# A change to a kernel

A Trainium2 kernel in Tile for eight cores. Each change is traced through the code before it is run; then its result is given, and at the end why.

## The inputs

From the reference program:

~~~python
kernel_name = 'mk_xattn_seq_d2_seqx_r4_de43a6'
~~~

The reference program's inputs, by name, type and shape, before any split over the cores:

~~~text
x: bfloat16 [16, 128, 256]
ctx_768: bfloat16 [16, 128, 192]
L0_xattn_ln1_w: bfloat16 [256]
L0_xattn_ln1_b: bfloat16 [256]
L0_xattn_ln2_w: bfloat16 [192]
L0_xattn_ln2_b: bfloat16 [192]
L0_xattn_ln3_w: bfloat16 [256]
L0_xattn_ln3_b: bfloat16 [256]
L0_xattn_Wq: bfloat16 [256, 256]
L0_xattn_Wkv: bfloat16 [192, 512]
L0_xattn_Wproj: bfloat16 [256, 256]
L0_xattn_bproj: bfloat16 [256]
L0_xattn_W1: bfloat16 [256, 1024]
L0_xattn_b1: bfloat16 [1024]
L0_xattn_W2: bfloat16 [1024, 256]
L0_xattn_b2: bfloat16 [256]
L1_xattn_norm_w: bfloat16 [256]
L1_xattn_wq: bfloat16 [256, 256]
L1_xattn_wkv: bfloat16 [192, 512]
L1_xattn_wout: bfloat16 [256, 256]
~~~

## The kernel

This version passes the check below. Lines that stand in the diff are not repeated here, as marked.

~~~python
import numpy as np
import ml_dtypes
import concourse.tile as tile
import concourse.bass as bass
from concourse import mybir
from concourse.replica_groups import PhysicalAddress, logical_to_physical_core_id
from concourse.kernels.custom_comms.operand import get_peer_info
BF = mybir.dt.bfloat16
F32 = mybir.dt.float32
ACT = mybir.ActivationFunctionType
OP = mybir.AluOpType
AX = mybir.AxisListType
CORES = ("core_a", "core_b", "hbm")
def input_shard_spec():
    return {"x": (CORES, None, None), "ctx_768": (CORES, None, None)}
def _consts():
    p = np.arange(128)
    eye = np.eye(128)
    blk = (p[:, None] // 16 == p[None, :] // 16)
    bf = np.zeros((128, 768), np.float32)
    bf[:, 0:128] = -eye
    bf[:, 128:256] = blk
    bf[:, 256:384] = 1.0
    bf[:, 512:640] = eye
    inv = 1.0 / 10000.0 ** (np.arange(0, 16, 2, dtype=np.float32) / 16)
    d = p % 16
    fr = inv[d % 8][:, None] * np.arange(128, dtype=np.float32)[None, :]
    f32 = np.zeros((128, 258), np.float32)
    f32[:, 0:128] = np.cos(fr)
    f32[:, 128:256] = np.sin(fr) * np.where(d < 8, -1.0, 1.0)[:, None]
    mk = np.stack([(p // 16) % 2 == 0, (p // 16) % 2 == 1], 1).astype(np.float32)
    ind = np.zeros((8, 8, 128), np.float32)
    ind[np.arange(8), np.arange(8), :] = 1.0
    ind4 = np.zeros((4, 2, 128), np.float32)
    ind4[np.arange(4), np.arange(4) % 2, :] = 1.0
    b = ml_dtypes.bfloat16
    return bf.astype(b), f32, np.concatenate([eye, mk], 1).astype(b), ind.reshape(8, 1024).astype(b), ind4.reshape(4, 256).astype(b)
LIMIT = 1e20
SH = 34
def kernel(tc, ins, outs):
    nc = tc.nc
    out = outs[0]
    T, V, S, G = nc.tensor, nc.vector, nc.scalar, nc.gpsimd
    ET = mybir.EngineType
    cbf_np, cf_np, id_np, ind_np, ind4_np = _consts()
    cbf_d = nc.inline_tensor(cbf_np, name="cbf")
    cf_d = nc.inline_tensor(cf_np, name="cf32")
    id_d = nc.inline_tensor(id_np, name="idm")
    ind_d = nc.inline_tensor(ind_np, name="ind8")
    ind4_d = nc.inline_tensor(ind4_np, name="ind4")
    with (
        tc.sbuf_pool(name="w", bufs=1) as wp,
        tc.sbuf_pool(name="a", bufs=1) as ap,
        tc.sbuf_pool(name="r", bufs=2) as rp,
        tc.psum_pool(name="ps", bufs=1) as pp,
    ):
        x = [wp.tile([128, 256], BF, name=f"x{b}") for b in range(2)]
        y = [wp.tile([128, 192], BF, name=f"y{b}") for b in range(2)]
        cbf = wp.tile([128, 768], BF, name="cbf")
        cf = wp.tile([128, 258], F32, name="cf")
        idm = wp.tile([128, 130], BF, name="idm")
        mk = wp.tile([128, 2], F32, name="mk")
        ind = wp.tile([8, 8, 128], BF, name="ind")
        ind4 = wp.tile([4, 2, 128], BF, name="ind4")
        wq0 = wp.tile([128, 2, 256], BF, name="wq0")
        wkv0 = wp.tile([96, 2, 512], BF, name="wkv0")
        wp0 = wp.tile([128, 2, 256], BF, name="wp0")
        w1 = wp.tile([128, 2, 1024], BF, name="w1")
        w2 = wp.tile([128, 8, 256], BF, name="w2")
# ... lines 70 to 132 stand in the diff
        C = range(2)
        mv = [ap.tile([128, 2, 2], F32, name=f"mv{b}") for b in B]
        rs = [ap.tile([128, 2], F32, name=f"rs{b}") for b in B]
        xh = [ap.tile([128, 256], BF, name=f"xh{b}") for b in B]
        yh = [ap.tile([128, 192], BF, name=f"yh{b}") for b in B]
        xnT = [ap.tile([128, 2, 128], BF, name=f"xnT{b}") for b in B]
        ynT = [ap.tile([96, 2, 128], BF, name=f"ynT{b}") for b in B]
# ... lines 140 to 256 stand in the diff
                    mx = rp.tile([128, 4, 4], BF, name="mx")
                    for g in range(4):
                        gs = slice(32 * g, 32 * g + 32)
                        s1 = big([128, 4, 128])
                        for c in C:
# ... lines 262 to 363 stand in the diff
                for c in C:
# ... lines 365 to 431 stand in the diff
        T.matmul(cnt_ps[0:1, :], lhsT=cbf[:, 256:257], rhs=good[:], start=True, stop=True)
        cnt = ap.tile([1, 1], F32, name="cnt")
        V.tensor_reduce(out=cnt[:], in_=cnt_ps[0:1, :], axis=AX.X, op=OP.add)
        cnti = ap.tile([1, 1], mybir.dt.int32, name="cnti")
# ... lines 436 to 442 stand in the diff
            for arm in tc.SwitchCoreId([ET.Pool]):
                me = arm.logical % 8
                rank_pa = lambda r: PhysicalAddress.from_phys(logical_to_physical_core_id(arm.logical - me + r, arm.node_id_4), node_id=arm.node_id_4)
                if me == 0:
                    total = 0
                    for r in range(1, 8):
                        src = rank_pa(r)
                        total += bin(get_peer_info(src, arm.pa).peer_dma_mask).count("1")
                    cc.wait_entry_barrier(synchronizes=[every[:]])
                    cc.wait_inc(recv, total, acquire=[every[:]])
                else:
                    peer = get_peer_info(arm.pa, rank_pa(0))
                    cc.remote_dma(every[:, me, :], mine[:].rearrange("p b c -> p (b c)"), remote_sem=recv, pid=peer.peer_pid, routing_id=peer.peer_routing_id, dma_engine_mask=peer.peer_dma_mask)
        pid = nc.sync.partition_id()
        ov = out.rearrange("(r b) p c -> b p r c", b=2)
        nc.sync.dma_start(out=out[0:2].rearrange("b p c -> p b c"), in_=mine[:], cond=pid == 0)
        for b in range(2):
            nc.sync.dma_start(out=ov[b][:, 1:], in_=every[:].rearrange("p r (b c) -> p b r c", b=2)[:, b, 1:], cond=pid == 0)
~~~

## The check

Each version is built for the chip and then run in the instruction-level simulator with its race detector on. The run must end, and the outputs must be finite and agree with the reference within bounds. A version can fail by a data race, a semaphore race, a deadlock, NaN or inf, wrong values, a read of memory that it has not written, or a refusal by the build. The simulator fills memory that was never written with NaN and refuses most reads of bytes that still belong to an earlier tile. Tile gives a tile its slot at its first write; tiles of one tag take their slots in the order in which the code first writes them, while other ready work may be reordered; a deadlock over slots is found when the kernel is built.

## Change 1, to the kernel above

~~~diff
--- before.py
+++ after.py
@@ -70,63 +70,69 @@
         wq1 = wp.tile([128, 2, 256], BF, name="wq1")
         wkv1 = wp.tile([96, 2, 512], BF, name="wkv1")
         wo1 = wp.tile([128, 2, 256], BF, name="wo1")
-        va = wp.tile([8, 128], BF, name="va")
+        va = [wp.tile([4, 128], BF, name=f"va{i}") for i in range(2)]
         vb = wp.tile([6, 128], BF, name="vb")
         b1r = wp.tile([8, 128], BF, name="b1r")
         b4r = wp.tile([4, 128], BF, name="b4r")
         bpr = wp.tile([1, 256], BF, name="bpr")
         one = wp.tile([1, 128], BF, name="one")
-        cva = wp.tile([128, 8], F32, name="cva")
+        cva = [wp.tile([128, 4], F32, name=f"cva{i}") for i in range(2)]
         cvb = wp.tile([128, 6], F32, name="cvb")
-        S.preload_act_table_set('natural_log_exp_and_others')
-        V.memset(va[:], 0.0)
-        V.memset(one[:], 1.0)
         eps5 = wp.tile([128, 1], F32, name="eps5")
         csh = wp.tile([128, 1], F32, name="csh")
         mhalf = wp.tile([128, 1], F32, name="mhalf")
-        V.memset(mhalf[:], -0.5)
-        V.memset(eps5[:], 1e-5)
-        V.memset(csh[:], 0.5 * SH * float(np.log(2.0)))
+        VX0 = [ap.tile([128, 16, 17], BF, name=f"VX0{b}") for b in range(2)]
+        VX1 = [ap.tile([128, 16, 17], BF, name=f"VX1{b}") for b in range(2)]
         L = "L0_xattn_"
         r2 = lambda n, p: ins[n].rearrange("(r p) -> r p", p=p)
+        V.memset(va[1][:], 0.0)
         nc.sync.dma_start(out=x[0][:], in_=ins["x"][0])
-        nc.scalar.dma_start(out=y[0][:], in_=ins["ctx_768"][0])
-        nc.gpsimd.dma_start(out=idm[:], in_=id_d[:])
-        nc.sync.dma_start(out=va[0:2, :], in_=r2(L + "ln1_w", 128))
-        nc.scalar.dma_start(out=wq0[:], in_=ins[L + "Wq"].rearrange("(c p) n -> p c n", p=128))
-        nc.gpsimd.dma_start(out=va[4:6, 0:96], in_=r2(L + "ln2_w", 96))
-        nc.sync.dma_start(out=va[2:4, :], in_=r2(L + "ln1_b", 128))
-        nc.gpsimd.dma_start(out=va[6:8, 0:96], in_=r2(L + "ln2_b", 96))
+        nc.sync.dma_start(out=y[0][:], in_=ins["ctx_768"][0])
+        nc.scalar.dma_start(out=idm[:], in_=id_d[:])
+        nc.scalar.dma_start(out=va[0][0:2, :], in_=r2(L + "ln1_w", 128))
+        nc.scalar.dma_start(out=va[0][2:4, :], in_=r2(L + "ln1_b", 128))
+        S.preload_act_table_set('natural_log_exp_and_others')
+        nc.gpsimd.dma_start(out=va[1][0:2, 0:96], in_=r2(L + "ln2_w", 96))
+        nc.gpsimd.dma_start(out=va[1][2:4, 0:96], in_=r2(L + "ln2_b", 96))
+        nc.sync.dma_start(out=wq0[:], in_=ins[L + "Wq"].rearrange("(c p) n -> p c n", p=128))
         nc.sync.dma_start(out=wkv0[:], in_=ins[L + "Wkv"].rearrange("(c p) n -> p c n", p=96))
         nc.sync.dma_start(out=x[1][:], in_=ins["x"][1])
         nc.sync.dma_start(out=y[1][:], in_=ins["ctx_768"][1])
-        nc.gpsimd.dma_start(out=bpr[:], in_=ins[L + "bproj"].rearrange("(a n) -> a n", a=1))
         nc.sync.dma_start(out=wkv1[:], in_=ins["L1_xattn_wkv"].rearrange("(c p) n -> p c n", p=96))
         nc.sync.dma_start(out=wp0[:], in_=ins[L + "Wproj"].rearrange("(c p) n -> p c n", p=128))
+        nc.sync.dma_start(out=cf[:], in_=cf_d[:])
+        nc.sync.dma_start(out=cbf[:], in_=cbf_d[:])
+        nc.gpsimd.dma_start(out=bpr[:], in_=ins[L + "bproj"].rearrange("(a n) -> a n", a=1))
+        nc.gpsimd.dma_start(out=vb[0:2, :], in_=r2(L + "ln3_w", 128))
+        nc.gpsimd.dma_start(out=vb[2:4, :], in_=r2(L + "ln3_b", 128))
+        nc.gpsimd.dma_start(out=vb[4:6, :], in_=r2("L1_xattn_norm_w", 128))
         nc.gpsimd.dma_start(out=b4r[0:2, :], in_=r2(L + "bproj", 128))
         nc.gpsimd.dma_start(out=b4r[2:4, :], in_=r2(L + "b2", 128))
         nc.gpsimd.dma_start(out=ind4[:], in_=ind4_d[:].rearrange("p (a b) -> p a b", b=128))
-        nc.gpsimd.dma_start(out=vb[0:2, :], in_=r2(L + "ln3_w", 128))
-        nc.gpsimd.dma_start(out=vb[2:4, :], in_=r2(L + "ln3_b", 128))
-        nc.gpsimd.dma_start(out=vb[4:6, :], in_=r2("L1_xattn_norm_w", 128))
         nc.gpsimd.dma_start(out=b1r[:], in_=r2(L + "b1", 128))
         nc.gpsimd.dma_start(out=ind[:], in_=ind_d[:].rearrange("p (a b) -> p a b", b=128))
-        nc.sync.dma_start(out=cf[:], in_=cf_d[:])
-        nc.sync.dma_start(out=cbf[:], in_=cbf_d[:])
         nc.sync.dma_start(out=w1[:], in_=ins[L + "W1"].rearrange("(c p) n -> p c n", p=128))
         nc.sync.dma_start(out=w2[:], in_=ins[L + "W2"].rearrange("(c p) n -> p c n", p=128))
         nc.sync.dma_start(out=wq1[:], in_=ins["L1_xattn_wq"].rearrange("(c p) n -> p c n", p=128))
         nc.sync.dma_start(out=wo1[:], in_=ins["L1_xattn_wout"].rearrange("(c p) n -> p c n", p=128))
+        for b in range(2):
+            V.memset(VX0[b][:], 1.0)
+            V.memset(VX1[b][:], 1.0)
+        V.memset(one[:], 1.0)
+        V.memset(mhalf[:], -0.5)
+        V.memset(eps5[:], 1e-5)
+        V.memset(csh[:], 0.5 * SH * float(np.log(2.0)))
         ident = idm[:, 0:128]
         nident = cbf[:, 0:128]
         blk = cbf[:, 128:256]
         ones = cbf[:, 256:384]
-        V.tensor_copy(out=mk[:], in_=idm[:, 128:130])
         mask = [mk[:, 0:1], mk[:, 1:2]]
         def misc(shape, dt=F32):
-            return pp.tile(shape, dt, name="misc", tag="misc", bufs=3)
+            return pp.tile(shape, dt, name="misc", tag="misc", bufs=2)
         def big(shape, dt=F32):
             return pp.tile(shape, dt, name="s", tag="s", bufs=4)
+        def kbank(shape, dt=F32):
+            return pp.tile(shape, dt, name="k", tag="k", bufs=1)
         def mm(o, l, r, st, sp):
             T.matmul(o, lhsT=l, rhs=r, start=st, stop=sp, skip_group_check=True)
         B = range(2)
@@ -140,117 +146,171 @@
         yT = ap.tile([96, 2, 256], BF, name="yT")
         QT0 = [ap.tile([128, 2, 128], BF, name=f"QT0{b}") for b in B]
         KM0 = [ap.tile([128, 2, 2, 128], BF, name=f"KM0{b}") for b in B]
-        VX0 = [ap.tile([128, 16, 17], BF, name=f"VX0{b}") for b in B]
-        VX1 = [ap.tile([128, 16, 17], BF, name=f"VX1{b}") for b in B]
-        for b in B:
-            G.memset(VX0[b][:], 1.0)
-            G.memset(VX1[b][:], 1.0)
-        def affine(dst, ps, cv, wi, bi, n):
-            V.tensor_scalar(out=dst[:, 0, :], in0=ps[0:n, 0, :], scalar1=cv[0:n, wi:wi + 1], scalar2=cv[0:n, bi:bi + 1], op0=OP.mult, op1=OP.add)
-            S.activation(out=dst[:, 1, :], in_=ps[0:n, 1, :], func=ACT.Identity, scale=cv[0:n, wi + 1:wi + 2], bias=cv[0:n, bi + 1:bi + 2])
-        def prep_a(b):
-            for i, src in enumerate((x[b], y[b])):
-                st = rp.tile([128, 6], F32, name="st")
-                V.bn_stats(out=st[:], in_=src[:])
-                V.bn_aggr(out=mv[b][:, i, :], in_=st[:])
-                S.activation(out=rs[b][:, i:i + 1], in_=mv[b][:, i, 1:2], func=ACT.Ln, bias=eps5[:], scale=1.0)
-                S.activation(out=rs[b][:, i:i + 1], in_=rs[b][:, i:i + 1], func=ACT.Exp, scale=-0.5)
-            for i, (src, dst) in enumerate(((x[b], xh[b]), (y[b], yh[b]))):
-                V.tensor_scalar(out=dst[:], in0=src[:], scalar1=mv[b][:, i, 0:1], scalar2=rs[b][:, i:i + 1], op0=OP.subtract, op1=OP.mult)
-        def prep_b(b):
-            xt_ps = misc([128, 2, 128], BF)
-            for c in C:
-                T.transpose(xt_ps[:, c, :], xh[b][:, c * 128:(c + 1) * 128], ident)
-            yt_ps = misc([128, 2, 128], BF)
-            for c in C:
-                T.transpose(yt_ps[0:96, c, :], yh[b][:, c * 96:(c + 1) * 96], ident)
-            affine(xnT[b], xt_ps, cva, 0, 2, 128)
-            affine(ynT[b], yt_ps, cva, 4, 6, 96)
-        def prep_c(b):
-            q_ps = big([128, 2, 128])
-            for co in C:
-                for ci in C:
-                    mm(q_ps[:, co, :], wq0[:, ci, co * 128:(co + 1) * 128], xnT[b][:, ci, :], ci == 0, ci == 1)
-            S.copy(out=QT0[b][:], in_=q_ps[:])
-            k_ps = big([128, 2, 128])
-            for co in C:
-                for ci in C:
-                    mm(k_ps[:, co, :], wkv0[:, ci, co * 128:(co + 1) * 128], ynT[b][:, ci, :], ci == 0, ci == 1)
-            V.tensor_scalar(out=KM0[b][:, 0], in0=k_ps[:], scalar1=mask[0], scalar2=None, op0=OP.mult)
-            S.activation(out=KM0[b][:, 1], in_=k_ps[:], func=ACT.Copy, scale=mask[1])
-            v_ps = misc([128, 256])
-            for ci in C:
-                mm(v_ps[:], ynT[b][:, ci, :], wkv0[:, ci, 256:512], ci == 0, ci == 1)
-            V.tensor_copy(out=VX0[b][:, :, 0:16], in_=v_ps[:].rearrange("p (h d) -> p h d", d=16))
-        prep_a(0)
-        va_ps = misc([128, 8], BF)
-        T.transpose(va_ps[:], va[:], idm[0:8, 0:8])
-        V.tensor_copy(out=cva[:], in_=va_ps[:])
-        prep_b(0)
-        prep_c(0)
-        prep_a(1)
-        prep_b(1)
-        prep_c(1)
         wqs = ap.tile([128, 2, 256], BF, name="wqs")
         wqP = ap.tile([128, 2, 256], BF, name="wqP")
         wkP = ap.tile([96, 2, 256], BF, name="wkP")
         h4 = lambda a: a.rearrange("p c (h e d) -> p c h e d", e=2, d=8)
         KM1 = [ap.tile([128, 2, 2, 128], BF, name=f"KM1{b}") for b in B]
-        cosT = cf[:, 0:128].unsqueeze(1)
-        sinT = cf[:, 128:256].unsqueeze(1)
-        def later_a():
-            vb_ps = misc([128, 6], BF)
-            T.transpose(vb_ps[:], vb[:], idm[0:6, 0:6])
-            V.tensor_copy(out=cvb[:], in_=vb_ps[:])
-            yr_ps = misc([128, 2, 256], BF)
-            for b in B:
-                for c in C:
-                    T.transpose(yr_ps[0:96, c, b * 128:(b + 1) * 128], y[b][:, c * 96:(c + 1) * 96], ident)
-            V.tensor_copy(out=yT[:], in_=yr_ps[0:96])
-            for e in C:
-                G.tensor_copy(out=h4(wkP[:])[:, :, :, e, :], in_=h4(wkv1[:, :, 0:256])[:, :, :, 1 - e, :])
+        cosT = cf[:, 0:128].unsqueeze(1).to_broadcast([128, 2, 128])
+        sinT = cf[:, 128:256].unsqueeze(1).to_broadcast([128, 2, 128])
+        mine = ap.tile([128, 2, 256], BF, name='mine')
+        flags = ap.tile([128, 4], F32, name='flags')
+        def affine(dst, ps, cv, wi, bi, n, both):
+            V.tensor_scalar(out=dst[:, 0, :], in0=ps[0:n, 0, :], scalar1=cv[0:n, wi:wi + 1], scalar2=cv[0:n, bi:bi + 1], op0=OP.mult, op1=OP.add)
+            if both:
+                V.tensor_scalar(out=dst[:, 1, :], in0=ps[0:n, 1, :], scalar1=cv[0:n, wi + 1:wi + 2], scalar2=cv[0:n, bi + 1:bi + 2], op0=OP.mult, op1=OP.add)
+            else:
+                S.activation(out=dst[:, 1, :], in_=ps[0:n, 1, :], func=ACT.Identity, scale=cv[0:n, wi + 1:wi + 2], bias=cv[0:n, bi + 1:bi + 2])
+        def stats(b):
+            for i, src in enumerate((x[b], y[b])):
+                st = rp.tile([128, 6], F32, name="st")
+                V.bn_stats(out=st[:], in_=src[:])
+                V.bn_aggr(out=mv[b][:, i, :], in_=st[:])
+        def rstd(b):
+            S.activation(out=rs[b][:], in_=mv[b][:, :, 1], func=ACT.Ln, bias=eps5[:], scale=1.0)
+            S.activation(out=rs[b][:], in_=rs[b][:], func=ACT.Exp, scale=-0.5)
+        def hat(b):
+            for i, (src, dst) in enumerate(((x[b], xh[b]), (y[b], yh[b]))):
+                V.tensor_scalar(out=dst[:], in0=src[:], scalar1=mv[b][:, i, 0:1], scalar2=rs[b][:, i:i + 1], op0=OP.subtract, op1=OP.mult)
+        def cols(i):
+            ps = misc([128, 4], BF)
+            T.transpose(ps[:], va[i][:], idm[0:4, 0:4])
+            V.tensor_copy(out=cva[i][:], in_=ps[:])
+        def xT_t(b):
+            ps = misc([128, 2, 128], BF)
+            for c in C:
+                T.transpose(ps[:, c, :], xh[b][:, c * 128:(c + 1) * 128], ident)
+            return ps
+        def yT_t(b):
+            ps = misc([128, 2, 128], BF)
+            for c in C:
+                T.transpose(ps[0:96, c, :], yh[b][:, c * 96:(c + 1) * 96], ident)
+            return ps
+        def qproj(b, ps):
+            for co in C:
+                for ci in C:
+                    mm(ps[:, co, :], wq0[:, ci, co * 128:(co + 1) * 128], xnT[b][:, ci, :], ci == 0, ci == 1)
+        def kproj(b, ps):
+            for co in C:
+                for ci in C:
+                    mm(ps[:, co, :], wkv0[:, ci, co * 128:(co + 1) * 128], ynT[b][:, ci, :], ci == 0, ci == 1)
+        def vproj(b, ps):
+            for ci in C:
+                mm(ps[:], ynT[b][:, ci, :], wkv0[:, ci, 256:512], ci == 0, ci == 1)
+        def kmask(b, ps):
+            V.tensor_scalar(out=KM0[b][:, 0], in0=ps[:], scalar1=mask[0], scalar2=None, op0=OP.mult)
+            S.activation(out=KM0[b][:, 1], in_=ps[:], func=ACT.Copy, scale=mask[1])
+        def vx(dst, ps):
+            V.tensor_copy(out=dst[:, :, 0:16], in_=ps[:].rearrange("p (h d) -> p h d", d=16))
+        KQ = [{} for b in B]
+        def k1_mm(b):
+            o = KQ[b]
+            bs = slice(b * 128, (b + 1) * 128)
+            o["u"] = kbank([128, 2, 2, 128])
+            for e, w in enumerate((wkv1, wkP)):
+                for co in C:
+                    for ci in C:
+                        mm(o["u"][:, e, co, :], w[:, ci, co * 128:(co + 1) * 128], yT[:, ci, bs], ci == 0, ci == 1)
+        def k1_sq(b):
+            o = KQ[b]
+            o["sq"] = rp.tile([128, 2, 128], BF, name="sq")
+            S.activation(out=o["sq"][:], in_=o["u"][:, 0], func=ACT.Square)
+        def k1_t1(b):
+            o = KQ[b]
+            o["t1"] = rp.tile([128, 2, 128], BF, name="t1")
+            V.tensor_tensor(out=o["t1"][:], in0=o["u"][:, 0], in1=cosT, op=OP.mult)
+        def k1_t2(b):
+            o = KQ[b]
+            o["t2"] = rp.tile([128, 2, 128], BF, name="t2")
+            V.tensor_tensor(out=o["t2"][:], in0=o["u"][:, 1], in1=sinT, op=OP.mult)
+        def k1_add(b):
+            o = KQ[b]
+            o["t"] = rp.tile([128, 2, 128], BF, name="t")
+            G.tensor_tensor(out=o["t"][:], in0=o["t1"][:], in1=o["t2"][:], op=OP.add)
+        def k1_ss(b):
+            o = KQ[b]
+            o["ss"] = kbank([128, 2, 128])
+            mm(o["ss"][:], blk, o["sq"][:], True, True)
+        def k1_max(b):
+            o = KQ[b]
+            o["sc"] = rp.tile([128, 2, 128], F32, name="sc")
+            V.tensor_scalar(out=o["sc"][:], in0=o["ss"][:], scalar1=1e-24, scalar2=None, op0=OP.max)
+        def k1_norm(b):
+            o = KQ[b]
+            S.activation(out=o["sc"][:], in_=o["sc"][:], func=ACT.Ln, scale=float(2.0 ** SH))
+            o["l"] = rp.tile([128, 2, 128], BF, name="lk")
+            S.activation(out=o["l"][:], in_=o["sc"][:], func=ACT.Exp, scale=-0.5, bias=csh[:])
+        def k1_mask(b):
+            o = KQ[b]
+            G.tensor_tensor(out=o["t"][:], in0=o["t"][:], in1=o["l"][:], op=OP.mult)
+            for j in C:
+                G.tensor_scalar(out=KM1[b][:, j], in0=o["t"][:], scalar1=mask[j], scalar2=None, op0=OP.mult)
+        def v1(b):
+            ps = misc([128, 256])
+            for ci in C:
+                mm(ps[:], yT[:, ci, b * 128:(b + 1) * 128], wkv1[:, ci, 256:512], ci == 0, ci == 1)
+            vx(VX1[b], ps)
+        def cols_b():
+            ps = misc([128, 6], BF)
+            T.transpose(ps[:], vb[:], idm[0:6, 0:6])
+            V.tensor_copy(out=cvb[:], in_=ps[:])
         def fold_q():
             for c in C:
                 G.tensor_scalar(out=wqs[:, c, :], in0=wq1[:, c, :], scalar1=cvb[:, 4 + c:5 + c], scalar2=None, op0=OP.mult)
             for e in C:
                 G.tensor_copy(out=h4(wqP[:])[:, :, :, e, :], in_=h4(wqs[:])[:, :, :, 1 - e, :])
-        def v1(b):
-            v_ps = misc([128, 256])
-            for ci in C:
-                mm(v_ps[:], yT[:, ci, b * 128:(b + 1) * 128], wkv1[:, ci, 256:512], ci == 0, ci == 1)
-            V.tensor_copy(out=VX1[b][:, :, 0:16], in_=v_ps[:].rearrange("p (h d) -> p h d", d=16))
-        def k1(b):
-            bs = slice(b * 128, (b + 1) * 128)
-            u = misc([128, 2, 128])
-            uP = misc([128, 2, 128])
-            for t, w in ((u, wkv1), (uP, wkP)):
-                for co in C:
-                    for ci in C:
-                        mm(t[:, co, :], w[:, ci, co * 128:(co + 1) * 128], yT[:, ci, bs], ci == 0, ci == 1)
-            sq = rp.tile([128, 2, 128], BF, name="sq")
-            S.activation(out=sq[:], in_=u[:], func=ACT.Square)
-            t1 = rp.tile([128, 2, 128], BF, name="t1")
-            t2 = rp.tile([128, 2, 128], BF, name="t2")
-            V.tensor_tensor(out=t1[:], in0=u[:], in1=cosT.to_broadcast([128, 2, 128]), op=OP.mult)
-            V.tensor_tensor(out=t2[:], in0=uP[:], in1=sinT.to_broadcast([128, 2, 128]), op=OP.mult)
-            G.tensor_tensor(out=t1[:], in0=t1[:], in1=t2[:], op=OP.add)
-            ss = misc([128, 2, 128])
-            mm(ss[:], blk, sq[:], True, True)
-            sc = rp.tile([128, 2, 128], F32, name="sc")
-            V.tensor_scalar(out=sc[:], in0=ss[:], scalar1=1e-24, scalar2=None, op0=OP.max)
-            S.activation(out=sc[:], in_=sc[:], func=ACT.Ln, scale=float(2.0 ** SH))
-            l = rp.tile([128, 2, 128], BF, name="l")
-            S.activation(out=l[:], in_=sc[:], func=ACT.Exp, scale=-0.5, bias=csh[:])
-            for j in C:
-                V.scalar_tensor_tensor(out=KM1[b][:, j], in0=t1[:], scalar=mask[j], in1=l[:], op0=OP.mult, op1=OP.mult)
-        mine = ap.tile([128, 2, 256], BF, name='mine')
-        flags = ap.tile([128, 4], F32, name='flags')
         class Batch:
             pass
+        def prep():
+            stats(0)
+            rstd(0)
+            V.tensor_copy(out=mk[:], in_=idm[:, 128:130])
+            cols(0)
+            hat(0)
+            xt0 = xT_t(0)
+            affine(xnT[0], xt0, cva[0], 0, 2, 128, False)
+            cols(1)
+            yt0 = yT_t(0)
+            yr = kbank([128, 2, 256], BF)
+            for b in B:
+                for c in C:
+                    T.transpose(yr[0:96, c, b * 128:(b + 1) * 128], y[b][:, c * 96:(c + 1) * 96], ident)
+            affine(ynT[0], yt0, cva[1], 0, 2, 96, False)
+            q0 = big([128, 2, 128])
+            qproj(0, q0)
+            S.copy(out=QT0[0][:], in_=q0[:])
+            k0 = big([128, 2, 128])
+            kproj(0, k0)
+            stats(1)
+            rstd(1)
+            kmask(0, k0)
+            S.copy(out=yT[:], in_=yr[0:96])
+            v0 = misc([128, 256])
+            vproj(0, v0)
+            hat(1)
+            vx(VX0[0], v0)
+            for e in C:
+                G.tensor_copy(out=h4(wkP[:])[:, :, :, e, :], in_=h4(wkv1[:, :, 0:256])[:, :, :, 1 - e, :])
+        def prep1():
+            xt1 = xT_t(1)
+            affine(xnT[1], xt1, cva[0], 0, 2, 128, True)
+            yt1 = yT_t(1)
+            affine(ynT[1], yt1, cva[1], 0, 2, 96, True)
+            q1 = kbank([128, 2, 128])
+            qproj(1, q1)
+            V.tensor_copy(out=QT0[1][:], in_=q1[:])
+            k1 = misc([128, 2, 128])
+            kproj(1, k1)
+            kmask(1, k1)
+        def prep2():
+            v1_ = misc([128, 256])
+            vproj(1, v1_)
+            vx(VX0[1], v1_)
         def layers(safe):
+            first = not safe
             accT = pp.tile([128, 2, 2, 128], F32, name="accT", tag="accT", bufs=1)
             st = [Batch() for b in B]
-            def scores(b, QT, KM, scale):
+            def scores(b, QT, KM):
                 o = st[b]
                 mx = None
                 if safe:
@@ -262,102 +322,116 @@
                             for j in C:
                                 mm(s1[:, 2 * c + j, :], QT[gs, c, :], KM[gs, j, c, :], True, True)
                         V.tensor_reduce(out=mx[:, g, :], in_=s1[:], axis=AX.X, op=OP.max)
-                o.PT = []
-                tiles = [big([128, 4, 128]) for g in range(4)]
+                o.S = [big([128, 4, 128]) for g in range(4)]
                 for c in C:
                     for j in C:
                         for g in range(4):
                             gs = slice(32 * g, 32 * g + 32)
                             i = 2 * c + j
-                            mm(tiles[g][:, i, :], KM[gs, j, c, :], QT[gs, c, :], True, not safe)
+                            mm(o.S[g][:, i, :], KM[gs, j, c, :], QT[gs, c, :], True, not safe)
                             if safe:
-                                mm(tiles[g][:, i, :], mx[:, g, i:i + 1].to_broadcast([128, 128]), nident, False, True)
-                for g in range(4):
+                                mm(o.S[g][:, i, :], mx[:, g, i:i + 1].to_broadcast([128, 128]), nident, False, True)
+                o.PT = []
+            def exps(b, scale, gs):
+                o = st[b]
+                for g in gs:
                     pt = rp.tile([128, 4, 128], BF, name="pt", tag="pt", bufs=8)
-                    S.activation(out=pt[:], in_=tiles[g][:], func=ACT.Exp, scale=scale)
+                    S.activation(out=pt[:], in_=o.S[g][:], func=ACT.Exp, scale=scale)
                     o.PT.append(pt)
-            def pv(b, VX, fl):
-                o = st[b]
-                o_ps = misc([128, 16, 17])
+            def pv(b, VX):
+                o = st[b]
+                o.o = misc([128, 16, 17])
                 for g in range(4):
                     for c in C:
                         for j in C:
                             h = 8 * c + 2 * g + j
-                            mm(o_ps[:, h, :], o.PT[g][:, 2 * c + j, :], VX[:, h, :], True, True)
+                            mm(o.o[:, h, :], o.PT[g][:, 2 * c + j, :], VX[:, h, :], True, True)
+            def onorm(b, fl):
+                o = st[b]
                 rc = rp.tile([128, 16], F32, name="rc")
-                V.reciprocal(out=rc[:], in_=o_ps[:, :, 16])
-                on = rp.tile([128, 256], BF, name="on")
-                V.tensor_tensor(out=on[:].rearrange("p (h d) -> p h d", d=16), in0=o_ps[:, :, 0:16], in1=rc[:].unsqueeze(2).to_broadcast([128, 16, 16]), op=OP.mult)
+                V.reciprocal(out=rc[:], in_=o.o[:, :, 16])
+                o.on = rp.tile([128, 256], BF, name="on")
+                V.tensor_tensor(out=o.on[:].rearrange("p (h d) -> p h d", d=16), in0=o.o[:, :, 0:16], in1=rc[:].unsqueeze(2).to_broadcast([128, 16, 16]), op=OP.mult)
                 if not safe:
                     jk = rp.tile([128, 16], F32, name="jk")
-                    V.scalar_tensor_tensor(out=jk[:], in0=rc[:], scalar=1.0, in1=o_ps[:, :, 16], op0=OP.mult, op1=OP.max, accum_out=fl)
+                    V.scalar_tensor_tensor(out=jk[:], in0=rc[:], scalar=1.0, in1=o.o[:, :, 16], op0=OP.mult, op1=OP.max, accum_out=fl)
+            def otr(b):
+                o = st[b]
                 ot_ps = misc([128, 2, 128], BF)
                 for c in C:
-                    T.transpose(ot_ps[:, c, :], on[:, c * 128:(c + 1) * 128], ident)
+                    T.transpose(ot_ps[:, c, :], o.on[:, c * 128:(c + 1) * 128], ident)
                 o.OT = rp.tile([128, 2, 128], BF, name="OT")
                 V.tensor_copy(out=o.OT[:], in_=ot_ps[:])
             def proj(b):
                 o = st[b]
-                acc = misc([128, 256])
-                mm(acc[:], ident, x[b][:], True, False)
-                mm(acc[:], one[:], bpr[:], False, False)
-                for c in C:
-                    mm(acc[:], o.OT[:, c, :], wp0[:, c, :], False, c == 1)
-                o.acc = acc
-            def projT(b):
-                o = st[b]
+                o.acc = misc([128, 256])
+                mm(o.acc[:], ident, x[b][:], True, False)
+                mm(o.acc[:], one[:], bpr[:], False, False)
+                for c in C:
+                    mm(o.acc[:], o.OT[:, c, :], wp0[:, c, :], False, c == 1)
+            def projT_x(b):
                 if b == 0:
                     mm(accT[:], b4r[:], ind4[:].unsqueeze(1).to_broadcast([4, 2, 2, 128]), True, False)
                 for co in C:
-                    cs = slice(co * 128, (co + 1) * 128)
-                    mm(accT[:, b, co, :], x[b][:, cs], ident, False, False)
+                    mm(accT[:, b, co, :], x[b][:, co * 128:(co + 1) * 128], ident, False, False)
+            def projT(b):
+                o = st[b]
+                for co in C:
                     for ci in C:
-                        mm(accT[:, b, co, :], wp0[:, ci, cs], o.OT[:, ci, :], False, False)
-            def ln3(b):
-                o = st[b]
-                acc = o.acc
+                        mm(accT[:, b, co, :], wp0[:, ci, co * 128:(co + 1) * 128], o.OT[:, ci, :], False, False)
+            def ln3_a(b):
+                o = st[b]
                 st3 = rp.tile([128, 6], F32, name="st3")
-                mv3 = rp.tile([128, 2], F32, name="mv3")
-                rs3 = rp.tile([128, 1], F32, name="rs3")
-                V.bn_stats(out=st3[:], in_=acc[:])
-                V.bn_aggr(out=mv3[:], in_=st3[:])
-                V.tensor_scalar(out=rs3[:], in0=mv3[:, 1:2], scalar1=1e-5, scalar2=None, op0=OP.add)
-                G.tensor_tensor(out=rs3[:], in0=rs3[:], in1=mhalf[:], op=OP.pow)
+                o.mv3 = rp.tile([128, 2], F32, name="mv3")
+                o.rs3 = rp.tile([128, 1], F32, name="rs3")
+                V.bn_stats(out=st3[:], in_=o.acc[:])
+                V.bn_aggr(out=o.mv3[:], in_=st3[:])
+                V.tensor_scalar(out=o.rs3[:], in0=o.mv3[:, 1:2], scalar1=1e-5, scalar2=None, op0=OP.add)
+                G.tensor_tensor(out=o.rs3[:], in0=o.rs3[:], in1=mhalf[:], op=OP.pow)
+            def ln3_b(b, both):
+                o = st[b]
                 h3 = rp.tile([128, 256], BF, name="h3")
-                V.tensor_scalar(out=h3[:], in0=acc[:], scalar1=mv3[:, 0:1], scalar2=rs3[:], op0=OP.subtract, op1=OP.mult)
+                V.tensor_scalar(out=h3[:], in0=o.acc[:], scalar1=o.mv3[:, 0:1], scalar2=o.rs3[:], op0=OP.subtract, op1=OP.mult)
                 ht_ps = misc([128, 2, 128], BF)
                 for c in C:
                     T.transpose(ht_ps[:, c, :], h3[:, c * 128:(c + 1) * 128], ident)
                 o.h3T = rp.tile([128, 2, 128], BF, name="h3T")
-                affine(o.h3T, ht_ps, cvb, 0, 2, 128)
-            def ffn1(b):
+                affine(o.h3T, ht_ps, cvb, 0, 2, 128, both)
+            def f_bias(b):
                 o = st[b]
                 o.hT = rp.tile([128, 8, 128], BF, name="hT")
+                o.f = [big([128, 4, 128]) for q in C]
                 for q in C:
-                    f_ps = big([128, 4, 128])
-                    mm(f_ps[:], b1r[:], ind[:, 4 * q:4 * q + 4, :], True, False)
-                    for k in range(4):
-                        n = 4 * q + k
-                        for ci in C:
-                            mm(f_ps[:, k, :], w1[:, ci, n * 128:(n + 1) * 128], o.h3T[:, ci, :], False, ci == 1)
-                    S.activation(out=o.hT[:, 4 * q:4 * q + 4, :], in_=f_ps[:], func=ACT.Gelu)
-            def ffn2(b):
-                o = st[b]
-                for n in range(8):
+                    mm(o.f[q][:], b1r[:], ind[:, 4 * q:4 * q + 4, :], True, False)
+            def ffn1(b, q):
+                o = st[b]
+                for k in range(4):
+                    n = 4 * q + k
+                    for ci in C:
+                        mm(o.f[q][:, k, :], w1[:, ci, n * 128:(n + 1) * 128], o.h3T[:, ci, :], False, ci == 1)
+                S.activation(out=o.hT[:, 4 * q:4 * q + 4, :], in_=o.f[q][:], func=ACT.Gelu)
+            def ffn2(b, q):
+                o = st[b]
+                for n in range(4 * q, 4 * q + 4):
                     for co in C:
                         mm(accT[:, b, co, :], w2[:, n, co * 128:(co + 1) * 128], o.hT[:, n, :], False, n == 7)
+            def x2(b):
+                o = st[b]
                 o.x2T = rp.tile([128, 2, 128], BF, name="x2T")
                 V.tensor_copy(out=o.x2T[:], in_=accT[:, b])
-            def qn_a(b):
-                o = st[b]
-                o.u = misc([128, 2, 128])
-                o.uP = misc([128, 2, 128])
-                for t, w in ((o.u, wqs), (o.uP, wqP)):
+            def q_u(b):
+                o = st[b]
+                o.u = kbank([128, 2, 2, 128])
+                for e, w in enumerate((wqs, wqP)):
                     for co in C:
                         for ci in C:
-                            mm(t[:, co, :], w[:, ci, co * 128:(co + 1) * 128], o.x2T[:, ci, :], ci == 0, ci == 1)
+                            mm(o.u[:, e, co, :], w[:, ci, co * 128:(co + 1) * 128], o.x2T[:, ci, :], ci == 0, ci == 1)
+            def q_sq(b):
+                o = st[b]
                 o.sq = rp.tile([128, 2, 128], BF, name="sq")
-                S.activation(out=o.sq[:], in_=o.u[:], func=ACT.Square)
+                S.activation(out=o.sq[:], in_=o.u[:, 0], func=ACT.Square)
+            def q_ms(b):
+                o = st[b]
                 sx = rp.tile([128, 2, 128], BF, name="sx")
                 G.tensor_tensor(out=sx[:], in0=o.x2T[:], in1=o.x2T[:], op=OP.mult)
                 ms = misc([128, 128])
@@ -365,67 +439,132 @@
                     mm(ms[:], ones, sx[:, c, :], c == 0, c == 1)
                 o.bnd = rp.tile([128, 128], F32, name="bnd")
                 V.tensor_scalar(out=o.bnd[:], in0=ms[:], scalar1=1e-24 / 256, scalar2=1e-29, op0=OP.mult, op1=OP.add)
-            def qn_b(b):
-                o = st[b]
-                ss = misc([128, 2, 128])
-                mm(ss[:], blk, o.sq[:], True, True)
-                t1 = rp.tile([128, 2, 128], BF, name="t1")
-                t2 = rp.tile([128, 2, 128], BF, name="t2")
-                V.tensor_tensor(out=t1[:], in0=o.u[:], in1=cosT.to_broadcast([128, 2, 128]), op=OP.mult)
-                V.tensor_tensor(out=t2[:], in0=o.uP[:], in1=sinT.to_broadcast([128, 2, 128]), op=OP.mult)
-                sc = rp.tile([128, 2, 128], F32, name="sc")
-                V.tensor_tensor(out=sc[:], in0=ss[:], in1=o.bnd[:].unsqueeze(1).to_broadcast([128, 2, 128]), op=OP.max)
-                V.tensor_tensor(out=t1[:], in0=t1[:], in1=t2[:], op=OP.add)
-                S.activation(out=sc[:], in_=sc[:], func=ACT.Ln, scale=float(2.0 ** SH))
+            def q_t(b):
+                o = st[b]
+                o.t1 = rp.tile([128, 2, 128], BF, name="t1")
+                o.t2 = rp.tile([128, 2, 128], BF, name="t2")
+                V.tensor_tensor(out=o.t1[:], in0=o.u[:, 0], in1=cosT, op=OP.mult)
+                V.tensor_tensor(out=o.t2[:], in0=o.u[:, 1], in1=sinT, op=OP.mult)
+            def q_ss(b):
+                o = st[b]
+                o.ss = misc([128, 2, 128])
+                mm(o.ss[:], blk, o.sq[:], True, True)
+            def q_max(b):
+                o = st[b]
+                o.sc = rp.tile([128, 2, 128], F32, name="sc")
+                V.tensor_tensor(out=o.sc[:], in0=o.ss[:], in1=o.bnd[:].unsqueeze(1).to_broadcast([128, 2, 128]), op=OP.max)
+                V.tensor_tensor(out=o.t1[:], in0=o.t1[:], in1=o.t2[:], op=OP.add)
+            def q_norm(b):
+                o = st[b]
+                S.activation(out=o.sc[:], in_=o.sc[:], func=ACT.Ln, scale=float(2.0 ** SH))
                 l = rp.tile([128, 2, 128], BF, name="l")
-                S.activation(out=l[:], in_=sc[:], func=ACT.Exp, scale=-0.5, bias=csh[:])
+                S.activation(out=l[:], in_=o.sc[:], func=ACT.Exp, scale=-0.5, bias=csh[:])
                 o.QT1 = rp.tile([128, 2, 128], BF, name="QT1")
-                V.tensor_tensor(out=o.QT1[:], in0=t1[:], in1=l[:], op=OP.mult)
+                V.tensor_tensor(out=o.QT1[:], in0=o.t1[:], in1=l[:], op=OP.mult)
+            def fin_x(b):
+                o = st[b]
+                o.fin = misc([128, 256])
+                for c in C:
+                    mm(o.fin[:], o.x2T[:, c, :], cbf[:, 512 - 128 * c:768 - 128 * c], c == 0, False)
             def fin(b):
                 o = st[b]
-                f = misc([128, 256])
-                for c in C:
-                    mm(f[:], o.x2T[:, c, :], cbf[:, 512 - 128 * c:768 - 128 * c], c == 0, False)
-                for c in C:
-                    mm(f[:], o.OT[:, c, :], wo1[:, c, :], False, c == 1)
-                V.tensor_copy(out=mine[:, b, :], in_=f[:])
-            with tc.manual_schedule(engines={ET.Activation}):
-                scores(0, QT0[0], KM0[0], 0.25)
-                scores(1, QT0[1], KM0[1], 0.25)
-                pv(0, VX0[0], flags[:, 0:1])
-                proj(0)
-                if not safe:
-                    later_a()
-                    k1(0)
-                projT(0)
-                pv(1, VX0[1], flags[:, 1:2])
-                proj(1)
-                if not safe:
-                    k1(1)
-                projT(1)
-                S.preload_act_table_set('gelu_and_others')
-                ln3(0)
-                ln3(1)
-                ffn1(0)
-                ffn2(0)
-                ffn1(1)
-                S.preload_act_table_set('natural_log_exp_and_others')
-                if not safe:
-                    fold_q()
-                    v1(0)
-                    v1(1)
-                qn_a(0)
-                ffn2(1)
-                qn_b(0)
-                scores(0, st[0].QT1, KM1[0], 4.0)
-                qn_a(1)
-                qn_b(1)
-                scores(1, st[1].QT1, KM1[1], 4.0)
-                pv(0, VX1[0], flags[:, 2:3])
-                fin(0)
-                pv(1, VX1[1], flags[:, 3:4])
-                fin(1)
-        layers(False)
+                for c in C:
+                    mm(o.fin[:], o.OT[:, c, :], wo1[:, c, :], False, c == 1)
+                V.tensor_copy(out=mine[:, b, :], in_=o.fin[:])
+            def side(f, *a):
+                if first:
+                    f(*a)
+            scores(0, QT0[0], KM0[0])
+            exps(0, 0.25, range(4))
+            side(prep1)
+            pv(0, VX0[0])
+            scores(1, QT0[1], KM0[1])
+            side(prep2)
+            onorm(0, flags[:, 0:1])
+            exps(1, 0.25, (0, 1))
+            otr(0)
+            side(k1_mm, 0)
+            side(k1_sq, 0)
+            side(cols_b)
+            exps(1, 0.25, (2, 3))
+            proj(0)
+            side(k1_t1, 0)
+            side(k1_t2, 0)
+            side(k1_add, 0)
+            side(k1_ss, 0)
+            ln3_a(0)
+            side(k1_max, 0)
+            projT_x(0)
+            projT_x(1)
+            projT(0)
+            side(k1_mm, 1)
+            side(k1_sq, 1)
+            side(k1_norm, 0)
+            pv(1, VX0[1])
+            ln3_b(0, True)
+            onorm(1, flags[:, 1:2])
+            side(k1_t1, 1)
+            side(k1_t2, 1)
+            otr(1)
+            side(k1_ss, 1)
+            side(k1_max, 1)
+            side(k1_norm, 1)
+            side(k1_add, 1)
+            S.preload_act_table_set('gelu_and_others')
+            f_bias(0)
+            ffn1(0, 0)
+            proj(1)
+            ln3_a(1)
+            projT(1)
+            ffn1(0, 1)
+            ffn2(0, 0)
+            side(fold_q)
+            ln3_b(1, False)
+            ffn2(0, 1)
+            x2(0)
+            f_bias(1)
+            ffn1(1, 0)
+            q_u(0)
+            q_sq(0)
+            ffn1(1, 1)
+            S.preload_act_table_set('natural_log_exp_and_others')
+            q_ms(0)
+            q_ss(0)
+            q_t(0)
+            q_max(0)
+            q_norm(0)
+            side(k1_mask, 0)
+            side(k1_mask, 1)
+            ffn2(1, 0)
+            ffn2(1, 1)
+            x2(1)
+            side(v1, 0)
+            side(v1, 1)
+            q_u(1)
+            q_sq(1)
+            scores(0, st[0].QT1, KM1[0])
+            q_ms(1)
+            q_ss(1)
+            q_t(1)
+            q_max(1)
+            exps(0, 4.0, (0, 1))
+            q_norm(1)
+            exps(0, 4.0, (2, 3))
+            scores(1, st[1].QT1, KM1[1])
+            pv(0, VX1[0])
+            onorm(0, flags[:, 2:3])
+            exps(1, 4.0, range(4))
+            otr(0)
+            fin_x(0)
+            fin(0)
+            pv(1, VX1[1])
+            onorm(1, flags[:, 3:4])
+            fin_x(1)
+            otr(1)
+            fin(1)
+        with tc.manual_schedule():
+            prep()
+            layers(False)
         good = ap.tile([128, 4], BF, name="good")
         V.tensor_scalar(out=good[:], in0=flags[:], scalar1=LIMIT, scalar2=None, op0=OP.is_le)
         cnt_ps = misc([128, 4])
@@ -436,7 +575,8 @@
         V.tensor_copy(out=cnti[:], in_=cnt[:])
         reg = nc.values_load(cnti[:], engines=[ET.PE, ET.DVE, ET.Activation, ET.Pool], min_val=0, max_val=512)
         with tc.If(reg < 512):
-            layers(True)
+            with tc.manual_schedule():
+                layers(True)
         every = ap.tile([128, 8, 512], BF, name="every")
         with tc.collective(replica_groups=[list(range(8))], shared_outs=[every[:]], sems=1) as cc:
             (recv,) = cc.sems
~~~

### Trace

**Step 1. Hunks in order.**
- Setup: `va`/`cva` become pairs of 4-row and 4-column tiles. `VX0`/`VX1` move up and are memset by Vector. DMAs move between queues. The `mk` copy moves into `prep`.
- PSUM tags: `misc` goes from 3 to 2 bufs, and `kbank` (tag `k`, 1 buf) is new.
- Prep: `prep_a/b/c`, `later_a` and `k1` are split into small functions. `yT` is evacuated by Scalar, and the `KM1` product moves to GpSimd.
- `layers`: scores, exps, normalise, transpose, ln3, ffn and q are split and interleaved, with `side` calls on the first pass only.
- Scheduling: `manual_schedule()` replaces the Activation-only form and covers `prep` and both `layers` calls.

**Step 2. PSUM space.** `misc` 2 + `s` 4 + `k` 1 + `accT` 1 = 8 banks. The largest `k` tile is [128,2,2,128] fp32 = 2048 B, exactly one bank. The `misc` tile [128,16,17] fp32 is 1088 B. The Trainium skill's PSUM page gives 8 banks of 2 KiB per partition, so it fits.

**Step 3. Setup data.** Does `cva` keep its columns? `va[0]` rows 0:2 are ln1_w and rows 2:4 are ln1_b, full width. `va[1]` is the same for ln2, 96 wide, with `V.memset(va[1][:], 0.0)` covering the tail. `cols(i)` transposes [4,128] with `idm[0:4, 0:4]`. `affine(..., 0, 2, ...)` then reads weights in columns 0,1 and biases in 2,3, which is right. `mask` is only an access pattern. `V.tensor_copy(out=mk[:]...)` in `prep` precedes the first `kmask`. The memset of `VX0`/`VX1` precedes `vx`, which leaves column 16 at 1.0. `rstd` reads `mv[b][:, :, 1]`, shape [128,2], and writes `rs[b]`, also [128,2].

**Step 4. Can `misc` with two slots deadlock?** Number the tiles as first written; with two slots, each needs all but one of the tiles before it to be released.
- Prep: M1 cols0, M2 xt0, M3 cols1, M4 yt0, M5 v0. M3 needs the `cva[0]` copy and M4 needs `affine(xnT[0])`, both earlier in order. M5 needs the `cva[1]` copy.
- First layer: M6 xt1, M7 yt1, M8 k1, M9 pv0, M10 `v1_`, M11 otr0, M12 cols_b, M13 acc0. M10 needs `kmask(1)`. Its Scalar half sits behind `exps(0)`, which needs only scores 0. M11 needs `onorm(0)`, already issued on Vector. M13 needs the OT copy.
- Middle: M14 pv1, M15 ht0, M16 otr1, M17 acc1, M18 ht1. M15 takes acc0's slot, and acc0's last reader is the `h3` write at the start of `ln3_b(0, True)`, before the transposes. M16 needs `onorm(1)`, which stands before `otr(1)`. M17 needs the `affine` of batch 0, and M18 the OT1 copy.
- Later: M19 ms0, M20 ss0, M21 and M22 for `v1`, M23 ms1, M24 ss1, M25 pv0, M26 otr0, M27 fin0, M28 pv1, M29 `fin_x(1)`, M30 otr1. M21 needs `bnd`, and M22 needs `q_max(0)`. M29 needs the `fin(0)` copy. M30 takes M28's slot, freed by `onorm(1)`; M29 stays open in the other.

Every release stands before the request, so no cycle arises.

**Step 5. The single `k` slot.** The order is yr, q1, u(0), ss(0), u(1), ss(1), q_u(0), q_u(1). q1 waits for `S.copy(out=yT[:], ...)`, issued in `prep`. u(0) waits for the QT0[1] copy. ss(0) waits for `k1_sq`, `k1_t1` and `k1_t2` of batch 0, all before `side(k1_ss, 0)`. u(1) waits for `k1_max(0)`, which precedes `side(k1_mm, 1)`. ss(1) follows sq, t1 and t2 of batch 1. q_u(0) needs `k1_max(1)`; q_u(1) needs `q_sq(0)` and `q_t(0)`. All precede.

**Step 6. The `s` slots and `pt`.** q0 and k0 come first, then four score tiles; the last two reuse q0 and k0 after the QT0 copy and `kmask(0)`. `scores(1)` follows all of `exps(0)`. The four `f` tiles follow `exps(1)`, and the second layer's scores follow the gelus. `pt` tiles 9 to 16 reuse ones consumed by the first `pv(0)` and `pv(1)`. In the safe pass each `s1` is freed by its own reduce before the score tiles need slots.

**Step 7. Do fixed engine orders cross?** GpSimd runs the wkP copies, k1_add(0), pow(0), k1_add(1), pow(1), fold_q, sx(0), masks, sx(1). Vector's `h3` of batch 0 waits for pow(0), behind k1_add(0), whose t1 and t2 come before it on Vector. Vector's `ln3_a(1)` comes after t2(1). Scalar's Identity in `ln3_b(1, False)` waits for ht(1) on the tensor engine, itself behind `ffn2(0, 0)`, which needs only the first gelu, earlier on Scalar. `x2(0)` needs `ffn2(0, 1)` and the second gelu, also earlier. `q_u(0)` needs `fold_q`, which needs `cvb`, copied much earlier. `scores(0, st[0].QT1, ...)` needs `k1_mask(0)`, ahead of sx(1). No crossing appears.

**Step 8. SBUF rotations.** `t` and `lk` each have exactly two tiles, live until `k1_mask`, in two bufs. The third `t1` (in `q_t(0)`) waits for `k1_add(0)`, and the third `sc` for `k1_norm(0)`. The third `sq` waits for `k1_ss(0)`. `OT` is renewed after `projT` has read it.

**Step 9. Accumulation.** The `accT` start matmul now opens in `projT_x(0)` and covers all 512 columns, so `projT_x(1)`, `projT` and `ffn2` all add with start False. The skill's PSUM page warns that a second start in a bank clears the other group's bits. Within `u`, each `co` group finishes before the next start, and `fin` stays alone in its bank while otr(1) writes another. `f_bias` starts each bank once.

**Step 10. Legality and values.** GpSimd's new products read only SBUF, as that engine must. `k1_t1` has one PSUM input. The separate mask multiply is by 0 or 1, so values match the fused form apart from the same bf16 rounding. `exps` follows the `o.PT = []` reset each time. `flags` columns 0 to 3 are each written once. Vector and Scalar both read k0's bank in `kmask`; the tracker orders engines on one bank.

**Step 11. Weighing.** No fault was found. The riskiest access is the acc0 bank reused by ht0 under two `misc` slots, closed by the `h3` line preceding the transposes. What remains is the unseen behaviour of a full manual schedule. The forecast is a pass.

Verdict before the run: it passes the check (chance of passing: 83 in 100).

### Result

The version passed the check.

## Why change 1 passed

A near version deadlocked:

~~~text
concourse.bass_interp.DeadlockException: Deadlock detected!
Tile k_471 (needed by I-472, InstMatmult from kernel.py::137) is waiting for a slot of tag 'k' (without tag= or offset=, a tile's tag is its name) of pool 'ps' (bufs=1); all of that tag's slots are held by k_424.
If the tiles on a line above must be live at the same time, raise bufs= for their tag or give some of them another tag.
Core 0, ins I-474, InstMatmult from kernel.py::362 deadlocked waiting for instruction I-472, InstMatmult from kernel.py::137 to start in instruction I-474
[cut]
~~~

From that version to this one:

~~~diff
--- before.py
+++ after.py
@@ -422,5 +422,5 @@
             def q_u(b):
                 o = st[b]
-                o.u = big([128, 2, 2, 128])
+                o.u = kbank([128, 2, 2, 128])
                 for e, w in enumerate((wqs, wqP)):
                     for co in C:
@@ -505,7 +505,7 @@
             onorm(1, flags[:, 1:2])
             side(k1_t1, 1)
+            side(k1_t2, 1)
+            otr(1)
             side(k1_ss, 1)
-            otr(1)
-            side(k1_t2, 1)
             side(k1_max, 1)
             side(k1_norm, 1)
~~~

The fragile place is tag `k`, with `bufs=1`. The tile written by `side(k1_ss, 1)` can take the slot only after every reader of batch 1's `u` is done: `k1_sq`, `k1_t1` and `k1_t2`. Here all three precede it, `side(k1_t2, 1)` immediately before `otr(1)`.

The near version issued `k1_ss(1)`, then `otr(1)`, then `k1_t2(1)`. Its message says `k_471`, needed by I-472, waits for the only slot, held by `k_424`. `k_424` is batch 1's `u` and `k_471` its `ss`: from that `u` up to that `ss` the near code makes 47 tiles and instructions, `u` included, which matches 424 to 471, and the `ss` matmul, `ot_ps` and the first transpose follow as 472 to 474. Under `tc.manual_schedule()` the `ss` matmul stands ahead of `otr`'s transposes on the tensor engine. Vector's OT copy needs those transposes and stands ahead of `k1_t2(1)`, the last reader of `u`. So the slot waits on an instruction behind its own waiter. The message's I-474, at a line that counts to `otr`'s `T.transpose`, waits on I-472, which fits.

The rule comes from the message (a tile waits while the tag's slots are held) and from the code's order. The move of `q_u` from `big` to `kbank` comes later and is not needed for this cycle; that move alone is not run.

The trace in hindsight. The forecast was right. Step 5 decided it: "ss(1) follows sq, t1 and t2 of batch 1" is exactly the order the near version broke. Recounted: 2 + 4 + 1 + 1 = 8 banks, and eight tiles of tag `k` on the first pass, each released before the next request. Step 11 ranked the `misc` slot of acc0 as riskiest, while the near run broke on `k`. Step 4 numbered only the first pass; the safe pass skips the `side` calls. Step 10's tracker claim and the working of a full manual schedule were not visible in the code; the simulator pass settles the schedule for that run, not for the chip.

To carry over. When a manual schedule shares a one-buffer PSUM tag, check that every reader of the old tile is issued before the next tile's first write, and that no reader sits on its engine behind work that waits for that write.
